# A change to a kernel

A Trainium2 kernel in raw Bass. Each change is traced through the code before it is run; then its result is given, and at the end why.

## The inputs

From the reference program:

~~~python
kernel_name = 'mk_perceiver_d2_seqx_r8_da69f1'
~~~

The reference program's inputs, by name, type and shape:

~~~text
x: float32 [2, 128, 128]
ctx_1024: float32 [2, 2048, 128]
mask_Bx1xSxS2_ff0: float32 [2, 1, 128, 2048]
L0_xattn_wq: float32 [128, 16, 8]
L0_xattn_wk: float32 [128, 16, 8]
L0_xattn_wv: float32 [128, 16, 8]
L0_xattn_wo: float32 [16, 8, 128]
L0_attn_W_dq: float32 [64, 128]
L0_attn_W_uq: float32 [128, 64]
L0_attn_W_dkv: float32 [64, 128]
L0_attn_W_uk: float32 [128, 64]
L0_attn_W_uv: float32 [128, 64]
L0_attn_W_o: float32 [128, 128]
L0_ffn_W: float32 [8, 128, 128]
L0_ffn_b: float32 [8, 128]
L0_ffn_logits: float32 [8]
L0_ffn_u: float32 [8]
L1_xattn_Wq: float32 [128, 128]
L1_xattn_Wk: float32 [128, 128]
L1_xattn_Wv: float32 [128, 128]
L1_xattn_Wo: float32 [128, 128]
L1_xattn_bo: float32 [128]
L1_attn_attn_w: float32 [384, 128]
L1_attn_attn_b: float32 [384]
L1_attn_out_w: float32 [128, 128]
L1_attn_out_b: float32 [128]
L1_ffn_router_weight: float32 [16, 128]
L1_ffn_e_bias: float32 [16]
L1_ffn_gate_w: float32 [16, 64, 128]
L1_ffn_up_w: float32 [16, 64, 128]
L1_ffn_down_w: float32 [16, 128, 64]
L1_ffn_sh_gate_w: float32 [128, 128]
L1_ffn_sh_up_w: float32 [128, 128]
L1_ffn_sh_down_w: float32 [128, 128]
~~~

## The kernel

This version passes the check below. Parts that the changes do not touch are left out, as marked.

~~~python
from contextlib import ExitStack
import numpy as np
import concourse.bass as bass
from concourse import mybir
F32 = mybir.dt.float32
BF16 = mybir.dt.bfloat16
U16 = mybir.dt.uint16
U32 = mybir.dt.uint32
I32 = mybir.dt.int32
ALU = mybir.AluOpType
ACT = mybir.ActivationFunctionType
AX = mybir.AxisListType
P = 128
B = 2
H = 16
HD = P // H
SK = 2048
NP = H // 2
NN = NP * B
KB = SK // P
PARTS = 3
# ... lines 22 to 26 left out
VP = 32
U = 4
E = 16
FB = E * 64 // P
FB1 = FB + 1
GROUPS = 4
SCALE = float(HD) ** -0.5
BIG = 3.0e38
BIGHALF = 2.0e38
EPS = 1e-5
ROUTED_SCALE = 2.5
# ... lines 38 to 53 stand in the diff
def perceiver_kernel(nc, packA, packB, packC, packR, packM, ffnW, ffnb, mask, ctxT, selq_d, rep_d, out):
    with ExitStack() as ctx:
        def sb(name, shape, dt=F32):
            return ctx.enter_context(nc.sbuf_tensor(name, shape, dt))
        sems = {}
        def S(name):
            if name not in sems:
                sems[name] = ctx.enter_context(nc.semaphore(name))
            return sems[name]
        bank = ctx.enter_context(nc.psum_tensor("bank", [P, 8, 512], F32))
        kscr = nc.dram_tensor("k_scratch", (2, B, PARTS, H, HD, SK), BF16, kind="Internal").ap()
        wA = sb("wA", [P, PK_A_W])
        wB = sb("wB", [P, PK_B_W])
        wC = sb("wC", [64, PK_C_W])
# ... lines 68 to 71 left out
        selq = sb("selq", [P, PARTS * NP * P], BF16)
        rep = sb("rep", [E, FB * P])
        ident_b = sb("ident_b", [P, P], BF16)
        two_ident = sb("two_ident", [P, 2, P])
# ... lines 76 to 78 left out
        kpair = [sb(f"kpair{i}", [P, SK], BF16) for i in range(U)]
        vpair = [sb(f"vpair{i}", [P, KB, VP]) for i in range(2)]
        q_f = sb("q_f", [P, B * P])
# ... lines 82 to 98 left out
        y0 = sb("y0", [P, B])
        yt = sb("yt", [P, B])
# ... lines 101 to 110 stand in the diff
        o_flat = sb("o_flat", [P, B, 512])
        s_mx = sb("s_mx", [P, 8, 4])
        s_rec = sb("s_rec", [P, B, H])
        att = sb("att", [P, B, P])
        attT = sb("attT", [P, B * P])
        w_g = sb("w_g", [P, P])
        w_gT = sb("w_gT", [P, P])
        k_effT = sb("k_effT", [64, P])
        v_eff = sb("v_eff", [64, P])
        wk_eff = sb("wk_eff", [P, P])
        wv_eff = sb("wv_eff", [P, P])
        gum = sb("gum", [1, 64])
# ... lines 123 to 125 left out
        flag_f = sb("flag_f", [P, 2])
        flag_i = sb("flag_i", [1, 1], I32)
        ones_col = sb("ones_col", [P, 1])
# ... lines 129 to 149 left out
        def B_(k, w=P):
            return wB[:, PK_B[k]:PK_B[k] + w]
        def C_(k):
            return wC[:, PK_C[k]:PK_C[k] + P]
        def R_(k, w=P):
            return wR[0:1, PK_R[k]:PK_R[k] + w]
        ident = A_("ident")
        ones_row = R_("ones")
        sel_o = B_("sel_o", 18).rearrange("p (a c) -> p a c", a=2)
        WK = [A_("wk0"), B_("wk1")]
        WV = [A_("wv0"), B_("wv1")]
        WQ = [A_("wq0"), B_("wq1")]
        WO = [A_("wo0"), B_("wo1")]
# ... lines 163 to 171 stand in the diff
            sp.dma_start(wA[:, :], packA).then_inc(S("in_A"), 16)
# ... lines 173 to 185 stand in the diff
                                     kparts[:, kp, b * SK:(b + 1) * SK]).then_inc(S(f"k_stored{b}"), 16)
            def load_k(l, p, b, u):
                for a in range(2):
                    row = a * HOFF
                    for kp in range(PARTS):
                        times = K_TIMES[kp]
                        src = kscr[l, b, kp, bass.ds(p * 2 + a, 1), :, :].rearrange("h d t -> (h d) t")
                        src = src.unsqueeze(0).to_broadcast([times, HD, SK])
                        sp.dma_start(kpair[u][row:row + times * HD, :], src).then_inc(S(f"k_loaded{u}"), 16)
                        row += times * HD
            def cross_k(l):
                for b in range(B):
                    sp.wait_ge(S(f"k_stored{b}"), 16 * PARTS * (l + 1))
                for n in range(3):
# ... lines 200 to 205 stand in the diff
                        load_k(l, i * 2 + (u + 3) // 2, (u + 3) % B, (u + 3) % U)
                sp.wait_ge(S("b_done"), 8 * (NN * l + 12))
                load_k(l, NP - 1, 1, 3)
            store_k(0)
            sp.wait_ge(S("k_ones"), U)
# ... lines 211 to 221 stand in the diff
            sp.wait_ge(S("out_done"), 16)
        @block.gpsimd
        def _(pool):
# ... lines 225 to 237 stand in the diff
            def prep_k(l, c):
                pool.wait_ge(S("k_mid"), 8 * l + c + 1)
                cols = slice(c * 512, (c + 1) * 512)
                pool.tensor_tensor(kparts[:, 2, cols], k_rest[c % 2][:, :], kparts[:, 1, cols], ALU.subtract) \
                    .then_inc(S("k_low"), 1)
            def cross_v(l):
                pool.wait_ge(S("v_copied"), 8 * (l + 1))
# ... lines 245 to 250 left out
                with pool.Fori(0, 4) as i:
                    for u in range(U):
                        W = KB * VW
                        src = vl[:, bass.ds(i * (U * W) + u * W, W)].rearrange("p (k w) -> p k w", w=VW)
                        one(i * U + u, src, u)
            def causal(l):
                for w in range(8):
                    pool.wait_ge(S("s_copied"), 8 * l + w + 1)
                    v = s_sb[:, w, :].rearrange("p (h k) -> p h k", h=4)
# ... lines 260 to 271 stand in the diff
            pool.wait_ge(S("v_pair"), NN)
# ... lines 273 to 285 stand in the diff
            norm("n5")
            for f in range(FB):
                pool.wait_ge(S("f_inner"), f + 1)
                pool.wait_ge(S("f_weight"), f // 2 + 1)
                pool.tensor_tensor(f_h[:, f, :], f_h[:, f, :], f_c[:, f, :], ALU.mult).then_inc(S("f_scaled"), 1)
        @block.scalar
        def _(act):
# ... lines 293 to 298 left out
            def copy(dst, src, scale=1.0):
                return act.activation(dst, src, ACT.Copy, scale=scale)
            def prep_k(l, c):
                k = 8 * l + c
                act.wait_ge(S("k_proj"), k + 1)
                if l and c % 4 == 0:
                    act.wait_ge(S(f"k_stored{c // 4}"), 16 * PARTS)
                copy(kparts[:, 0, c * 512:(c + 1) * 512], bank[:, k_bank(l, c), :]).then_inc(S("k_high"), 1)
            def prep_v(l, c):
                act.wait_ge(S("v_proj"), 8 * l + c + 1)
                b, kb = c // 4, (c % 4) * 4
                copy(v_all[l][:, :, b, kb:kb + 4, 0:16].rearrange("p a k w -> p k a w"),
                     bank[:, v_bank(l, c), :].rearrange("p (k a w) -> p k a w", k=4, a=NP)).then_inc(S("v_copied"), 1)
            def norm(ph):
                act.wait_ge(S(f"{ph}_xnTp"), 1)
                copy(xnT[:, :], bank[:, 0, 0:256]).then_inc(S(f"{ph}_xnT"), 1)
            def query(l):
                act.wait_ge(S("q_proj"), l + 1)
                copy(q_f[:, :], bank[:, 1, 0:256], SCALE).then_inc(S("q_f"), 1)
                act.wait_ge(S("q_f"), l + 1)
                copy(q_parts[:, 0, :], q_f[:, :]).then_inc(S("q_high"), 1)
            def cross(l):
# ... lines 321 to 330 left out
                def take_o(n, u):
                    act.wait_ge(S("pv_done"), n * 4 + (C_PV + 4 * g0))
                    copy(o_sb[(u + 1) % 2][:, :], bank[:, 7, 0:256]).then_inc(S("o_taken"), 1)
# ... lines 334 to 360 left out
                with act.Fori(0, 3) as i:
                    for v in range(1, U + 1):
                        body(i * U + v, v, True, True)
                for v in range(1, U):
                    n = 12 + v
                    body(n, v, n + 3 < NN, n + 1 < NN, n - 14 if n >= 14 else None)
# ... lines 367 to 375 stand in the diff
                copy(v32[:, :, :, 0:HD], bank[:, 3, 0:256].rearrange("p (b h d) -> p b h d", b=B, d=HD)) \
# ... lines 377 to 385 stand in the diff
                    copy(pT[:, w, :], bank[:, w % 2, :]).then_inc(S("p_copied1"), 1)
# ... lines 387 to 394 stand in the diff
                        p_copy(w - 5)
# ... lines 396 to 402 stand in the diff
            act.wait_ge(S("in_R"), 16)
            link(act.activation(gum[:, 0:8], R_("u", 8), ACT.Ln))
            act.activation(gum[:, 8:16], gum[:, 0:8], ACT.Ln, scale=-1.0).then_inc(S("gum_ln"), 1)
            act.wait_ge(S("gum_shift"), 1)
# ... lines 407 to 432 stand in the diff
            norm("n5")
            act.wait_ge(S("r_logits"), 1)
# ... lines 435 to 443 left out
            copy(combT[:, :], bank[0:E, 2, 0:256]).then_inc(S("combT"), 1)
# ... lines 445 to 451 left out
        def _(dve):
# ... lines 453 to 463 left out
            V.memset(ones_col[:, :], 1.0).then_inc(S("exp_done"), C_EXP)
            V.memset(r_gs[:, :, :], -BIG).then_inc(S("o_div"), C_DIV)
# ... lines 466 to 472 stand in the diff
                for b in range(B):
# ... lines 474 to 481 stand in the diff
                link(V.tensor_scalar(yt[:, :], yt[:, :], -0.5, 1.5, ALU.mult, ALU.add))
                link(V.tensor_tensor(rstd[:, :], yt[:, :], y0[:, :], ALU.mult))
# ... lines 484 to 489 stand in the diff
                dve.wait_ge(S("k_high"), k + 1)
                if k >= 2:
                    dve.wait_ge(S("k_low"), k - 1)
                V.tensor_tensor(k_rest[c % 2][:, :], bank[:, k_bank(l, c), :], kparts[:, 0, cols], ALU.subtract) \
                    .then_inc(S("k_rest1"), 1)
                dve.wait_ge(S("k_rest1"), k + 1)
                V.tensor_copy(kparts[:, 1, cols], k_rest[c % 2][:, :]).then_inc(S("k_mid"), 1)
            def query(l):
                dve.wait_ge(S("q_high"), l + 1)
                link(V.tensor_tensor(q_rest[:, :], q_f[:, :], q_parts[:, 0, :], ALU.subtract))
                link(V.tensor_copy(q_parts[:, 1, :], q_rest[:, :]))
                V.tensor_tensor(q_parts[:, 2, :], q_rest[:, :], q_parts[:, 1, :], ALU.subtract) \
                    .then_inc(S("q_split"), 1)
            def cross(l):
# ... lines 504 to 509 left out
                def rows(n, u):
# ... lines 511 to 519 left out
                def divide(n, off, b):
                    ps = bank[:, 6, 256:256 + 18].rearrange("p (a c) -> p a c", a=2)
                    dve.wait_ge(S("o_heads"), n + 16 * l)
                    V.reciprocal(o_rec[:, :], ps[:, :, HD]).then_inc(S("o_rec"), 1)
# ... lines 524 to 537 left out
                for n in range(3):
                    for w in range(4):
                        maxima(n, n, w)
                    if n < 2:
                        rows(n, n)
                with dve.Fori(0, 3) as i:
                    for v in range(1, U + 1):
                        body(i * U + v, v, i, True, True)
                for v in range(1, U):
                    n = 12 + v
# ... lines 548 to 555 stand in the diff
                link(last)
# ... lines 557 to 571 stand in the diff
                        .then_inc(S("s_max"), 1)
                def s_sub(w):
                    dve.wait_ge(S("s_max"), 8 * l + w + 1)
                    v = s_sb[:, w, :].rearrange("p (h k) -> p h k", h=4)
                    V.tensor_tensor(v, v, s_mx[:, w, :].unsqueeze(2).to_broadcast([P, 4, P]), ALU.subtract) \
                        .then_inc(S("s_sub"), 1)
                def p_copy(w):
                    dve.wait_ge(S("p_trans"), 8 * l + w + 1)
                    V.tensor_copy(pT[:, w, :], bank[:, w % 2, :]).then_inc(S("p_copied0"), 1)
# ... lines 581 to 589 stand in the diff
                    dve.wait_ge(S("o_back"), 2 * l + b + 1)
                    o = bank[:, 5 + b, :].rearrange("p (h w) -> p h w", w=VP)
                    link(V.reciprocal(s_rec[:, b, :], o[:, :, HD]))
                    V.tensor_tensor(att[:, b, :].rearrange("p (h d) -> p h d", h=H), o[:, :, 0:HD],
                                    s_rec[:, b, :].unsqueeze(2).to_broadcast([P, H, HD]), ALU.mult) \
                        .then_inc(S("att"), 1)
                dve.wait_ge(S("att"), 2 * l + 2)
                if l == 0:
                    link(V.tensor_tensor(x[:, :, :], att[:, :, :], x[:, :, :], ALU.add))
                else:
                    dve.wait_ge(S("att_out"), 1)
                    link(V.tensor_tensor(x[:, :, :], bank[:, 4, 0:256].rearrange("p (b d) -> p b d", b=B), x[:, :, :],
                                         ALU.add))
            dve.wait_ge(S("in_R"), 16)
# ... lines 604 to 646 stand in the diff
            self_attention(1)
            norm("n5")
            dve.wait_ge(S("r_exp"), 1)
            link(V.tensor_scalar(r_e[:, :, :], r_e[:, :, :], 1.0, None, ALU.add))
            link(V.reciprocal(r_sc[:, :, :], r_e[:, :, :]))
            link(V.tensor_tensor(r_scb[:, :, :], r_sc[:, :, :],
                                 bank[:, 1, 64:64 + E].unsqueeze(1).to_broadcast([P, B, E]), ALU.add))
            g4 = r_scb[:, :, :].rearrange("p b (g k) -> p (b g) k", k=4)
            V.tensor_tensor(r_six[:, :, 0:3], g4[:, :, 0:3], g4[:, :, 1:4], ALU.add)
            V.tensor_tensor(r_six[:, :, 3:5], g4[:, :, 0:2], g4[:, :, 2:4], ALU.add)
            link(V.tensor_tensor(r_six[:, :, 5:6], g4[:, :, 0:1], g4[:, :, 3:4], ALU.add))
# ... lines 658 to 683 left out
            V.tensor_tensor(comb[:, :, :], r_mr2[:, :, :], r_sum[:, :].unsqueeze(2).to_broadcast([P, B, E]),
                            ALU.mult).then_inc(S("comb"), 1)
            for f in range(FB1 + 1):
                if f < FB1:
# ... lines 688 to 690 left out
                    V.scalar_tensor_tensor(f_a[:, f % 2, :], f_t[:, f, :], 1.0, bank[:, 3 + f % 4, 0:256],
                                           ALU.add, ALU.mult).then_inc(S("f_silu"), 1)
                if f:
                    dve.wait_ge(S("f_silu"), f)
                    V.scalar_tensor_tensor(f_h[:, f - 1, :], f_a[:, (f - 1) % 2, :], 0.5,
                                           bank[:, 3 + (f - 1) % 4, 256:512], ALU.mult, ALU.mult) \
                        .then_inc(S("f_inner"), 1)
            for b in range(B):
                dve.wait_ge(S("down_done"), 1)
                V.tensor_tensor(x[:, b, :], bank[:, b, 0:P], x[:, b, :], ALU.add).then_inc(S("y_ready"), 1)
        @block.tensor
        def _(pe):
            T = nc.tensor
            def mm(out_, lhsT, rhs, start=True, stop=True, **kw):
                return T.matmul(out_, lhsT=lhsT, rhs=rhs, start=start, stop=stop, **kw)
            def prep_k(l, c):
# ... lines 707 to 719 stand in the diff
                last.then_inc(S("v_proj"), 1)
            def norm(ph):
                for b in range(B):
                    pe.wait_ge(S(f"{ph}_xn"), b + 1)
                    last = T.transpose(bank[:, 0, b * P:(b + 1) * P], xn[:, b, :], ident)
                last.then_inc(S(f"{ph}_xnTp"), 1)
                pe.wait_ge(S(f"{ph}_xnT"), 1)
            def query(l):
                mm(bank[:, 1, 0:256], WQ[l], xnT[:, :]).then_inc(S("q_proj"), 1)
            def cross(l, masked):
                g0 = NN * l
                def put(p_off, b, done, extra=None):
# ... lines 732 to 737 left out
                    last.then_inc(S(done), 1)
# ... lines 739 to 743 left out
                def a_unit(n, u, w):
                    if w == 0:
                        pe.wait_ge(S("qm_put"), n + (g0 + 1))
                        pe.wait_ge(S(f"k_loaded{u % U}"), (n - u % U) * 24 + 96 * (g0 // U + 1))
# ... lines 748 to 825 left out
                for k in range(4):
# ... lines 827 to 835 left out
                    if k < 3:
                        m, w = ahead[2 * k + 1]
# ... lines 838 to 843 stand in the diff
                for v in range(1, U):
                    n = 12 + v
# ... lines 846 to 848 left out
            def cross_out(l):
                pe.wait_ge(S("o_div"), 16 * (l + 1) + C_DIV)
                pe.wait_ge(S("max_done"), 4 * NN * (l + 1))
                if l == 0:
                    pe.wait_ge(S("k_rest1"), 8 + 3)
                for b in range(B):
# ... lines 855 to 888 stand in the diff
                        pe.wait_ge(S(f"p_copied{w % 2}"), 4 * l + w // 2)
                    for h in range(4):
                        last = T.transpose(bank[:, w % 2, h * P:(h + 1) * P], s_sb[:, w, h * P:(h + 1) * P], ident)
                    last.then_inc(S("p_trans"), 1)
                def values(w):
# ... lines 894 to 900 stand in the diff
                    pe.wait_ge(S("o_flat"), 2 * l + b + 1)
                    for g in range(4):
# ... lines 903 to 914 stand in the diff
                        transposes(w - 4)
                        if w >= 5:
# ... lines 917 to 920 left out
                if l:
                    pe.wait_ge(S("att"), 4)
                    for b in range(B):
                        last = T.transpose(bank[:, 3, b * P:(b + 1) * P], att[:, b, :], ident)
                    last.then_inc(S("attT_p"), 1)
                    pe.wait_ge(S("attT"), 1)
                    for b in range(B):
                        mm(bank[:, 4, b * P:(b + 1) * P], attT[:, b * P:(b + 1) * P], B_("aoT"), stop=False)
                        last = mm(bank[:, 4, b * P:(b + 1) * P], ones_row, R_("bout"), start=False)
                    last.then_inc(S("att_out"), 1)
            pe.wait_ge(S("in_A"), 16)
# ... lines 932 to 955 stand in the diff
            pe.wait_ge(S("m_zero"), 2)
            pe.wait_ge(S("v_copied"), 8)
            pe.wait_ge(S("idents"), 1)
            entries = pe.value_load(flag_i[0:1, 0:1], min_val=0, max_val=P * B * SK)
            with pe.If(entries > 0):
                cross(0, True)
# ... lines 962 to 984 stand in the diff
            cross_out(1)
            norm("n4")
            self_attention(1)
            norm("n5")
            for b in range(B):
                mm(bank[:, 1, b * E:(b + 1) * E], xnT[:, b * P:(b + 1) * P], B_("router", E))
            mm(bank[:, 1, 64:64 + E], ones_row, R_("ebias", E)).then_inc(S("r_logits"), 1)
# ... lines 992 to 1032 left out
def constants():
    one = np.uint16(0x3F80)
    selq = np.zeros((P, PARTS, NP, P), np.uint16)
    for h in range(H):
        for s, (_, qp) in enumerate(SLOTS):
            for d in range(HD):
                selq[h * HD + d, qp, h // 2, (h % 2) * HOFF + s * HD + d] = one
    sel_o = np.zeros((P, 2, 9), np.float32)
    for t in range(4):
        for a in range(2):
            for d in range(HD):
# ... lines 1044 to 1060 stand in the diff
                            f["L0_xattn_wv"].reshape(P, P), f["L0_xattn_wo"].reshape(P, P), ident], axis=1)
    aw = f["L1_attn_attn_w"].reshape(H, 3, HD, P)
    ab = f["L1_attn_attn_b"].reshape(H, 3, HD)
    aq, ak, av = (aw[:, i].reshape(P, P).T for i in range(3))
# ... lines 1065 to 1071 stand in the diff
                            f["L1_ffn_e_bias"], np.ones(P, np.float32)])[None, :]
    down = np.concatenate([f["L1_ffn_down_w"].transpose(0, 2, 1).reshape(E * 64, P), f["L1_ffn_sh_down_w"].T], axis=0)
    packM = np.concatenate([f["L1_ffn_gate_w"].reshape(E * 64, P).T, f["L1_ffn_sh_gate_w"].T,
                            f["L1_ffn_up_w"].reshape(E * 64, P).T, f["L1_ffn_sh_up_w"].T,
                            down.reshape(FB1, P, P).transpose(1, 0, 2).reshape(P, FB1 * P)], axis=1)
    ctxT = f["ctx_1024"].reshape(B * SK, P).T
    ins = dict(packA=packA, packB=packB, packC=packC, packR=packR, packM=packM, ffnW=f["L0_ffn_W"], ffnb=f["L0_ffn_b"],
               mask=f["mask_Bx1xSxS2_ff0"], ctxT=ctxT, selq_d=selq, rep_d=rep)
# ... lines 1080 to 1089 left out
~~~

## The check

Each version is built for the chip and then run in the instruction-level simulator with its race detector on. The run must end, and the outputs must be finite and agree with the reference within bounds. A version can fail by a data race, a semaphore race, a deadlock, NaN or inf, wrong values, a read of memory that it has not written, or a refusal by the build. The simulator fills memory that was never written with NaN and refuses most reads of bytes that still belong to an earlier tile.

## Change 1, to the kernel above

~~~diff
--- before.py
+++ after.py
@@ -38,16 +38,16 @@
 PK_A = dict(x=0, wq0=256, wk0=384, wv0=512, wo0=640, ident=768)
 PK_A_W = 896
 PK_B = dict(wk1=0, wv1=128, wq1=256, wo1=384, w_oT=512, w_uv=640, w_uk=704, aq=768, ak=896, av=1024,
-            aoT=1152, router=1280, hsel=1296, sel_o=1300, bq=1318, bk=1319)
-PK_B_W = 1320
+            aoT=1152, router=1280, hsel=1296, qsel=1300, sel_o=1304, bq=1322, bk=1323)
+PK_B_W = 1324
 PK_C = dict(w_dq=0, w_uqT=128, w_dkv=256)
 PK_C_W = 384
 PK_R = dict(u=0, logits=8, bo1=16, bv=144, bout=272, ebias=400, ones=416)
 PK_R_W = 544
 PK_M = dict(gate=0, up=1152, down=2304)
 PK_M_W = 3456
-K1_BANK = (0, 1, 2, 3, 4, 5, 4, 3)
-K1_UNIT = 2
+K1_BANK = (0, 1, 2, 3, 2, 3, 2, 3)
+SUB_POOL = (1, 3, 5)
 C_EXP = 4
 C_PV = 16
 C_DIV = 2
@@ -101,10 +101,9 @@
         rstd = sb("rstd", [P, B])
         xn = sb("xn", [P, B, P])
         xnT = sb("xnT", [P, B * P])
-        qT = sb("qT", [P, B * P])
-        kT = sb("kT", [P, B * P])
         dead_v = v_all[0][:, :, :, :, :].rearrange("p a b k w -> p (a b k w)")
         kexp = dead_v[:, 0:B * 4 * P].rearrange("p (b j k) -> p b j k", b=B, j=4)
+        qexp = dead_v[:, B * 4 * P + B * H * VP:2 * B * 4 * P + B * H * VP].rearrange("p (b g q) -> p b g q", b=B, g=4)
         v32 = dead_v[:, B * 4 * P:B * 4 * P + B * H * VP].rearrange("p (b h w) -> p b h w", b=B, h=H)
         s_sb = sb("s_sb", [P, 2 * 4, 512])
         pT = mask_s[:, :, :].rearrange("p b (w n) -> p (b w) n", n=512)
@@ -163,9 +162,9 @@
         def r_bank(k):
             return 2 if k % 2 else 7
         def k_bank(l, c):
-            return K1_BANK[c] if l else 6 + c % 2
+            return K1_BANK[c] if l else 4 + c % 4
         def v_bank(l, c):
-            return 7 if l else 4 + c % 2
+            return 7 - c % 2 if l else 2 + c % 2
         block = ctx.enter_context(nc.Block())
         @block.sync
         def _(sp):
@@ -173,13 +172,12 @@
             for c in range(4):
                 sp.dma_start(ctxT_s[:, c * 1024:(c + 1) * 1024], ctxT[:, c * 1024:(c + 1) * 1024]) \
                     .then_inc(S(f"in_ctx{c}"), 16)
-            sp.dma_start(selq[:, :].bitcast(U16), selq_d).then_inc(S("in_selq"), 16)
-            sp.dma_start(wB[:, :], packB).then_inc(S("in_B"), 16)
-            sp.dma_start(wC[:, :], packC).then_inc(S("in_C"), 16)
             for b in range(B):
                 sp.dma_start(mask_s[:, b, :], mask[b, 0, :, :]).then_inc(S("in_mask"), 16)
             def store_k(l):
                 for b in range(B):
+                    if l == 0 and b:
+                        sp.dma_start(selq[:, :].bitcast(U16), selq_d).then_inc(S("in_selq"), 16)
                     sp.wait_ge(S("k_low"), 8 * l + 4 * b + 4)
                     for kp in range(PARTS):
                         sp.dma_start(kscr[l, b, kp, :, :, :],
@@ -200,6 +198,9 @@
                     if l:
                         sp.wait_ge(S("b_done"), 8 * (NN * l + n - 3))
                     load_k(l, n // B, n % B, n)
+                    if l == 0 and n == 1:
+                        sp.dma_start(wB[:, :], packB).then_inc(S("in_B"), 16)
+                        sp.dma_start(wC[:, :], packC).then_inc(S("in_C"), 16)
                 with sp.Fori(0, 3) as i:
                     for u in range(U):
                         sp.wait_ge(S("b_done"), i * 32 + (8 * (NN * l + u) + 1))
@@ -211,11 +212,11 @@
             cross_k(0)
             sp.dma_start(wM[:, :], packM).then_inc(S("in_M"), 16)
             sp.dma_start(rep[:, :], rep_d).then_inc(S("in_M"), 16)
-            store_k(1)
             sp.wait_ge(S("idx"), 1)
             idx = sp.value_load(gidx[0:1, 0:1], min_val=0, max_val=7)
             sp.dma_start(wsel[:, :], ffnW[bass.ds(idx, 1), :, :]).then_inc(S("in_sel"), 16)
             sp.dma_start(bsel[:, :], ffnb[bass.ds(idx, 1), :]).then_inc(S("in_sel"), 16)
+            store_k(1)
             cross_k(1)
             sp.wait_ge(S("y_ready"), 2)
             sp.dma_start(out.rearrange("b t d -> t b d"), x).then_inc(S("out_done"), 16)
@@ -225,13 +226,8 @@
             pool.memset(mhalf[:, :], -0.5).then_inc(S("mhalf"), 1)
             for i in range(2):
                 pool.memset(vpair[i][:, :, :], 0.0).then_inc(S("v_zero"), 1)
-            for i in range(U):
+            for i in range(U // 2):
                 pool.memset(kpair[i][:, :], 1.0).then_inc(S("k_ones"), 1)
-            pool.wait_ge(S("in_A"), 16)
-            pool.tensor_copy(ident_b[:, :], ident)
-            for a in range(2):
-                last = pool.tensor_copy(two_ident[:, a, :], ident)
-            last.then_inc(S("idents"), 1)
             def norm(ph):
                 pool.wait_ge(S(f"{ph}_var"), 1)
                 pool.tensor_tensor(y0[:, :], ve[:, :], mhalf[:, :], ALU.pow).then_inc(S(f"{ph}_y0"), 1)
@@ -260,12 +256,20 @@
                     pool.affine_select(out=v, in_=v, compare_op=ALU.is_ge, fill=(-BIG if l == 0 else -10000.0),
                                        base=0, pattern=[[0, 4], [-1, P]], channel_multiplier=1) \
                         .then_inc(S("s_masked"), 1)
-                    if l == 0 and w == K1_UNIT:
-                        prep_k(1, 7)
+                    if w - 1 in SUB_POOL:
+                        pool.wait_ge(S("s_max"), 8 * l + w)
+                        v = s_sb[:, w - 1, :].rearrange("p (h k) -> p h k", h=4)
+                        pool.tensor_tensor(v, v, s_mx[:, w - 1, :].unsqueeze(2).to_broadcast([P, 4, P]),
+                                           ALU.subtract).then_inc(S("s_sub_pool"), 1)
             pool.wait_ge(S("mhalf"), 1)
             norm("n0")
             for c in range(8):
                 prep_k(0, c)
+            pool.wait_ge(S("in_A"), 16)
+            pool.tensor_copy(ident_b[:, :], ident)
+            for a in range(2):
+                last = pool.tensor_copy(two_ident[:, a, :], ident)
+            last.then_inc(S("idents"), 1)
             cross_v(0)
             for c in range(4):
                 prep_k(1, c)
@@ -273,13 +277,14 @@
             pool.memset(v32, 0.0).then_inc(S("v32_zero"), 1)
             pool.wait_ge(S("v32_zero"), 1)
             pool.memset(v32[:, :, :, HD:HD + 1], 1.0).then_inc(S("v32_ones"), 1)
+            norm("n1")
+            causal(0)
+            norm("n2")
             for c in range(4, 6):
                 prep_k(1, c)
-            norm("n1")
-            prep_k(1, 6)
-            causal(0)
-            norm("n2")
             norm("n3")
+            for c in range(6, 8):
+                prep_k(1, c)
             cross_v(1)
             norm("n4")
             causal(1)
@@ -367,9 +372,6 @@
                 take_o(NN, 0)
                 act.wait_ge(S("oT_p"), l + 1)
                 copy(oT[:, :], bank[:, 0, 0:256]).then_inc(S("oT"), 1)
-                if l == 0:
-                    for c in range(4, 7):
-                        prep_k(1, c)
             def self_attention(l):
                 act.wait_ge(S("v_self"), l + 1)
                 act.wait_ge(S("v32_ones"), 1)
@@ -377,9 +379,13 @@
                     .then_inc(S("v32"), 1)
                 def s_copy(w):
                     act.wait_ge(S("s_done"), 8 * l + w + 1)
-                    copy(s_sb[:, w, :], bank[:, 4 + w % 4, :]).then_inc(S("s_copied"), 1)
+                    copy(s_sb[:, w, :], bank[:, 4 + w % 3, :]).then_inc(S("s_copied"), 1)
                 def s_exp(w):
-                    act.wait_ge(S("s_sub"), 8 * l + w + 1)
+                    done = sum(k in SUB_POOL for k in range(w + 1))
+                    if w in SUB_POOL:
+                        act.wait_ge(S("s_sub_pool"), len(SUB_POOL) * l + done)
+                    else:
+                        act.wait_ge(S("s_sub"), (8 - len(SUB_POOL)) * l + w + 1 - done)
                     act.activation(s_sb[:, w, :], s_sb[:, w, :], ACT.Exp).then_inc(S("s_exp"), 1)
                 def p_copy(w):
                     act.wait_ge(S("p_trans"), 8 * l + w + 1)
@@ -387,8 +393,6 @@
                 for w in range(8 + 6):
                     if w < 8:
                         s_copy(w)
-                    if l == 0 and w == K1_UNIT:
-                        prep_k(1, 7)
                     if 3 <= w < 11:
                         s_exp(w - 3)
                     if w >= 6 and w % 2 == 0:
@@ -396,7 +400,7 @@
                     if w in (10, 13):
                         b = w // 13
                         act.wait_ge(S("pv_self"), 8 * l + 4 * b + 4)
-                        copy(o_flat[:, b, :], bank[:, 2 + 2 * b, :]).then_inc(S("o_flat"), 1)
+                        copy(o_flat[:, b, :], bank[:, 2 + b, :]).then_inc(S("o_flat"), 1)
                 if l:
                     act.wait_ge(S("attT_p"), 1)
                     copy(attT[:, :], bank[:, 3, 0:256]).then_inc(S("attT"), 1)
@@ -407,26 +411,33 @@
             act.activation(gum[:, 24:32], gum[:, 16:24], ACT.Exp).then_inc(S("gum_exp"), 1)
             act.wait_ge(S("gum_sum"), 1)
             act.activation(gum[:, 33:34], gum[:, 32:33], ACT.Ln).then_inc(S("gum_lse"), 1)
-            for c in range(2):
+            prep_k(0, 0)
+            norm("n0")
+            for c in range(1, 4):
                 prep_k(0, c)
-            norm("n0")
             query(0)
-            for c in range(2, 8):
+            for c in range(4, 8):
                 prep_k(0, c)
             for c in range(8):
                 prep_v(0, c)
             cross(0)
+            for c in range(2):
+                prep_v(1, c)
             norm("n1")
             self_attention(0)
-            for c in range(3):
+            for c in range(4, 6):
+                prep_k(1, c)
+            for c in range(2, 4):
                 prep_v(1, c)
             norm("n2")
-            for c in range(3, 6):
+            for c in range(6, 8):
+                prep_k(1, c)
+            for c in range(4, 6):
                 prep_v(1, c)
             norm("n3")
+            query(1)
             for c in range(6, 8):
                 prep_v(1, c)
-            query(1)
             cross(1)
             norm("n4")
             self_attention(1)
@@ -466,7 +477,18 @@
             V.memset(r_top[:, :, :], BIG)
             V.memset(r_top4[:, :, :], BIG).then_inc(S("pv_done"), C_PV)
             dve.wait_ge(S("pv_done"), C_PV)
-            def norm(ph, between=()):
+            def fold(step):
+                dve.wait_ge(S(f"fold{step}"), 1)
+                if step == 1:
+                    V.tensor_copy(w_g[:, :], bank[:, 4, 0:P])
+                    V.tensor_copy(w_gT[:, :], bank[:, 4, P:2 * P])
+                    V.tensor_copy(v_eff[:, :], bank[0:64, 4, 2 * P:3 * P]).then_inc(S("fold1_c"), 1)
+                elif step == 2:
+                    V.tensor_copy(wv_eff[:, :], bank[:, 5, 0:P])
+                    V.tensor_copy(k_effT[:, :], bank[0:64, 5, P:2 * P]).then_inc(S("fold2_c"), 1)
+                else:
+                    V.tensor_copy(wk_eff[:, :], bank[:, 4, 0:P]).then_inc(S("fold3_c"), 1)
+            def norm(ph, before=None, after=None):
                 for b in range(B):
                     last = V.bn_stats(st[:, b, :], x[:, b, :])
                 link(last)
@@ -474,8 +496,8 @@
                     last = V.bn_aggr(mv[:, b, :], st[:, b, :])
                 link(last)
                 V.tensor_scalar(ve[:, :], mv[:, :, 1], EPS, None, ALU.add).then_inc(S(f"{ph}_var"), 1)
-                for c in between:
-                    prep_k(1, c)
+                if before:
+                    before()
                 dve.wait_ge(S(f"{ph}_y0"), 1)
                 link(V.tensor_tensor(yt[:, :], y0[:, :], y0[:, :], ALU.mult))
                 link(V.tensor_tensor(yt[:, :], yt[:, :], ve[:, :], ALU.mult))
@@ -484,6 +506,8 @@
                 for b in range(B):
                     V.tensor_scalar(xn[:, b, :], x[:, b, :], mv[:, b, 0:1], rstd[:, b:b + 1],
                                     ALU.subtract, ALU.mult).then_inc(S(f"{ph}_xn"), 1)
+                if after:
+                    after()
             def prep_k(l, c):
                 k = 8 * l + c
                 cols = slice(c * 512, (c + 1) * 512)
@@ -548,8 +572,7 @@
                     body(n, v, 3, n + 2 < NN, n + 1 < NN, n - 14 if n >= 14 else None)
                 divide(NN, 16 * (NP - 1), 1)
                 if l == 0:
-                    for c in range(4, 6):
-                        prep_k(1, c)
+                    fold(1)
                 for b in range(B):
                     dve.wait_ge(S("o_out"), 2 * l + b + 1)
                     last = V.tensor_tensor(x[:, b, :], bank[:, 1 + b, 0:P], x[:, b, :], ALU.add)
@@ -557,15 +580,16 @@
             def self_attention(l):
                 bk, bq = (B_("bk", 1), B_("bq", 1)) if l else (0.0, 0.0)
                 for b in range(B):
+                    dve.wait_ge(S("q_self"), l + 1)
+                    q = bank[:, 1, b * P:(b + 1) * P].unsqueeze(1).to_broadcast([P, 4, P])
+                    V.scalar_tensor_tensor(qexp[:, b, :, :], q, bq,
+                                           B_("qsel", 4).unsqueeze(2).to_broadcast([P, 4, P]), ALU.add, ALU.mult) \
+                        .then_inc(S("qexp"), 1)
                     dve.wait_ge(S("k_self"), l + 1)
-                    V.scalar_tensor_tensor(kexp[:, b, :, :],
-                                           bank[:, 2, b * P:(b + 1) * P].unsqueeze(1).to_broadcast([P, 4, P]), bk,
+                    k = bank[:, 2, b * P:(b + 1) * P].unsqueeze(1).to_broadcast([P, 4, P])
+                    V.scalar_tensor_tensor(kexp[:, b, :, :], k, bk,
                                            B_("hsel", 4).unsqueeze(2).to_broadcast([P, 4, P]), ALU.add, ALU.mult) \
                         .then_inc(S("kexp"), 1)
-                    if b == 0:
-                        dve.wait_ge(S("q_self"), l + 1)
-                        V.tensor_scalar(qT[:, :], bank[:, 1, 0:256], bq, SCALE, ALU.add, ALU.mult) \
-                            .then_inc(S("qT"), 1)
                 def s_max(w):
                     dve.wait_ge(S("s_masked"), 8 * l + w + 1)
                     V.tensor_reduce(s_mx[:, w, :], s_sb[:, w, :].rearrange("p (h k) -> p h k", h=4), AX.X, ALU.max) \
@@ -581,9 +605,8 @@
                 for w in range(8 + 4):
                     if w < 8:
                         s_max(w)
-                        s_sub(w)
-                    if l == 0 and w == K1_UNIT:
-                        prep_k(1, 7)
+                        if w not in SUB_POOL:
+                            s_sub(w)
                     if w >= 4 and w % 2 == 0:
                         p_copy(w - 4)
                 for b in range(B):
@@ -604,43 +627,37 @@
             link(V.tensor_reduce(gum[:, 34:35], R_("logits", 8), AX.X, ALU.max))
             V.tensor_scalar(gum[:, 16:24], R_("logits", 8), gum[:, 34:35], None, ALU.subtract) \
                 .then_inc(S("gum_shift"), 1)
-            dve.wait_ge(S("gum_exp"), 1)
-            V.tensor_reduce(gum[:, 32:33], gum[:, 24:32], AX.X, ALU.add).then_inc(S("gum_sum"), 1)
+            for i in range(U // 2, U):
+                V.memset(kpair[i][:, :], 1.0).then_inc(S("k_ones"), 1)
+            def gum_sum():
+                dve.wait_ge(S("gum_exp"), 1)
+                V.tensor_reduce(gum[:, 32:33], gum[:, 24:32], AX.X, ALU.add).then_inc(S("gum_sum"), 1)
+            dve.wait_ge(S("in_A"), 16)
+            norm("n0", gum_sum)
             dve.wait_ge(S("gum_lse"), 1)
             link(V.tensor_scalar(gum[:, 36:44], gum[:, 16:24], gum[:, 33:34], None, ALU.subtract))
             dve.wait_ge(S("gum_ln"), 1)
             link(V.tensor_tensor(gum[:, 44:52], gum[:, 36:44], gum[:, 8:16], ALU.subtract))
             link(V.max(gum[:, 52:60], gum[:, 44:52]))
             V.max_index(gidx[:, :], gum[:, 52:60], gum[:, 44:52]).then_inc(S("idx"), 1)
-            dve.wait_ge(S("in_A"), 16)
-            norm("n0")
-            for c in range(2):
+            for c in range(4):
                 prep_k(0, c)
             query(0)
-            for c in range(2, 8):
+            for c in range(4, 8):
                 prep_k(0, c)
             dve.wait_ge(S("in_mask"), 32)
             mflat = mask_s[:, :, :].rearrange("p b t -> p (b t)")
             V.tensor_scalar(v_scratch(s_sb), mflat, 0.0, None, ALU.not_equal, ALU.add, accum_out=flag_f[:, 0:1]) \
                 .then_inc(S("flag_rows"), 1)
-            dve.wait_ge(S("fold1"), 1)
-            V.tensor_copy(w_g[:, :], bank[:, 2, 0:P])
-            V.tensor_copy(w_gT[:, :], bank[:, 2, P:2 * P])
-            V.tensor_copy(v_eff[:, :], bank[0:64, 2, 2 * P:3 * P]).then_inc(S("fold1_c"), 1)
-            dve.wait_ge(S("fold2"), 1)
-            V.tensor_copy(wv_eff[:, :], bank[:, 3, 0:P])
-            V.tensor_copy(k_effT[:, :], bank[0:64, 3, P:2 * P]).then_inc(S("fold2_c"), 1)
-            dve.wait_ge(S("fold3"), 1)
-            V.tensor_copy(wk_eff[:, :], bank[:, 2, 0:P]).then_inc(S("fold3_c"), 1)
             dve.wait_ge(S("flag_sum"), 1)
-            V.tensor_copy(flag_i[:, :], bank[0:1, 3, 0:1]).then_inc(S("flag"), 1)
+            V.tensor_copy(flag_i[:, :], bank[0:1, 1, 0:1]).then_inc(S("flag"), 1)
             cross(0)
-            norm("n1", (6,))
+            norm("n1", lambda: fold(2), lambda: fold(3))
             self_attention(0)
-            norm("n2")
+            norm("n2", lambda: prep_k(1, 4), lambda: prep_k(1, 5))
             dve.wait_ge(S("ff_out"), 1)
             link(V.tensor_tensor(x[:, :, :], bank[:, 1, 0:256].rearrange("p (b d) -> p b d", b=B), x[:, :, :], ALU.add))
-            norm("n3")
+            norm("n3", lambda: prep_k(1, 6), lambda: prep_k(1, 7))
             query(1)
             cross(1)
             norm("n4")
@@ -707,13 +724,14 @@
                 k = 8 * l + c
                 if l == 0:
                     pe.wait_ge(S(f"in_ctx{c // 2}"), 16)
-                if c >= 2:
-                    pe.wait_ge(S("k_rest1"), k - 1)
+                free = k - 1 if l else k - 3
+                if free > 0 and c >= (2 if l else 4):
+                    pe.wait_ge(S("k_rest1"), free)
                 mm(bank[:, k_bank(l, c), :], WK[l], ctxT_s[:, c * 512:(c + 1) * 512]).then_inc(S("k_proj"), 1)
             def prep_v(l, c):
                 k = 8 * l + c
-                if l or c >= 2:
-                    pe.wait_ge(S("v_copied"), k if l else k - 1)
+                if c >= 2:
+                    pe.wait_ge(S("v_copied"), k - 1)
                 for i in range(4):
                     last = mm(bank[:, v_bank(l, c), i * P:(i + 1) * P],
                               ctxT_s[:, c * 512 + i * P:c * 512 + (i + 1) * P], WV[l])
@@ -838,6 +856,7 @@
                         a_unit(m, m, w)
                 pe.wait_ge(S("qm_put"), g0 + 4)
                 put_exp(1, p_of(0, 1), 1)
+                pe.wait_ge(S("in_B"), 16)
                 with pe.Fori(0, 3) as i:
                     for v in range(1, U + 1):
                         body(i * U + v, v, i, True, True, True)
@@ -855,34 +874,42 @@
                     last = T.transpose(bank[:, 0, b * P:(b + 1) * P], onorm[:, b, :], ident)
                 last.then_inc(S("oT_p"), 1)
                 if l == 0:
-                    for c in range(4, 6):
-                        prep_k(1, c)
+                    pe.wait_ge(S("in_B"), 16)
+                    pe.wait_ge(S("in_C"), 16)
+                    mm(bank[:, 4, 0:P], C_("w_dq"), C_("w_uqT"))
+                    mm(bank[:, 4, P:2 * P], C_("w_uqT"), C_("w_dq"))
+                    mm(bank[0:64, 4, 2 * P:3 * P], B_("w_uv", 64), B_("w_oT")).then_inc(S("fold1"), 1)
                 pe.wait_ge(S("oT"), l + 1)
                 for b in range(B):
                     last = mm(bank[:, 1 + b, 0:P], oT[:, b * P:(b + 1) * P], WO[l], stop=(l == 0))
                     if l:
                         last = mm(bank[:, 1 + b, 0:P], ones_row, R_("bo1"), start=False)
                     last.then_inc(S("o_out"), 1)
+                if l == 0:
+                    pe.wait_ge(S("fold1_c"), 1)
+                    mm(bank[:, 5, 0:P], C_("w_dkv"), v_eff[:, :])
+                    mm(bank[0:64, 5, P:2 * P], B_("w_uk", 64), w_gT[:, :]).then_inc(S("fold2"), 1)
             def self_attention(l):
                 wq, wk, wv = (B_("aq"), B_("ak"), B_("av")) if l else (w_g[:, :], wk_eff[:, :], wv_eff[:, :])
-                mm(bank[:, 2, 0:256], wk, xnT[:, :]).then_inc(S("k_self"), 1)
                 mm(bank[:, 1, 0:256], wq, xnT[:, :]).then_inc(S("q_self"), 1)
                 if l == 0:
-                    pe.wait_ge(S("k_rest1"), 8 + 7)
+                    pe.wait_ge(S("fold3_c"), 1)
+                mm(bank[:, 2, 0:256], wk, xnT[:, :]).then_inc(S("k_self"), 1)
+                if l == 0:
+                    pe.wait_ge(S("k_rest1"), 8 + 4)
                 for b in range(B):
                     last = mm(bank[:, 3, b * P:(b + 1) * P], xnT[:, b * P:(b + 1) * P], wv, stop=(l == 0))
                     if l:
                         last = mm(bank[:, 3, b * P:(b + 1) * P], ones_row, R_("bv"), start=False)
                 last.then_inc(S("v_self"), 1)
-                pe.wait_ge(S("qT"), l + 1)
                 def scores(w):
                     b, g = w // 4, w % 4
-                    rows = slice(g * 32, (g + 1) * 32)
+                    pe.wait_ge(S("qexp"), 2 * l + b + 1)
                     pe.wait_ge(S("kexp"), 2 * l + b + 1)
-                    if w >= 4:
-                        pe.wait_ge(S("s_copied"), 8 * l + w - 3)
-                    mm(bank[:, 4 + g, :], qT[rows, b * P:(b + 1) * P],
-                       kexp[rows, b, :, :].rearrange("p j k -> p (j k)")).then_inc(S("s_done"), 1)
+                    if w >= 3:
+                        pe.wait_ge(S("s_copied"), 8 * l + w - 2)
+                    mm(bank[:, 4 + w % 3, :], qexp[:, b, g, :],
+                       kexp[:, b, :, :].rearrange("p j k -> p (j k)")).then_inc(S("s_done"), 1)
                 def transposes(w):
                     pe.wait_ge(S("s_exp"), 8 * l + w + 1)
                     if w >= 2:
@@ -894,7 +921,7 @@
                     b, g = w // 4, w % 4
                     pe.wait_ge(S(f"p_copied{w % 2}"), 4 * l + w // 2 + 1)
                     for t in range(4):
-                        last = mm(bank[t * 32:(t + 1) * 32, 2 + 2 * b, g * P:(g + 1) * P], v32[:, b, 4 * g + t, :],
+                        last = mm(bank[t * 32:(t + 1) * 32, 2 + b, g * P:(g + 1) * P], v32[:, b, 4 * g + t, :],
                                   pT[:, w, t * P:(t + 1) * P])
                     last.then_inc(S("pv_self"), 1)
                 def back(b):
@@ -903,12 +930,8 @@
                         last = T.transpose(bank[:, 5 + b, g * P:(g + 1) * P], o_flat[:, b, g * P:(g + 1) * P], ident)
                     last.then_inc(S("o_back"), 1)
                 for w in range(8 + 4):
-                    if w < 2:
-                        for g in range(4):
-                            scores(4 * w + g)
-                    if l == 0 and w == 0:
-                        pe.wait_ge(S("v32"), 1)
-                        prep_k(1, 7)
+                    if w < 8:
+                        scores(w)
                     if w >= 4:
                         if w == 4:
                             pe.wait_ge(S("v32"), l + 1)
@@ -932,24 +955,16 @@
             for c in range(2):
                 prep_k(0, c)
             norm("n0")
+            for c in range(2, 4):
+                prep_k(0, c)
             query(0)
-            for c in range(2, 8):
+            for c in range(4, 8):
                 prep_k(0, c)
             for c in range(8):
                 prep_v(0, c)
-            pe.wait_ge(S("in_B"), 16)
-            pe.wait_ge(S("in_C"), 16)
-            mm(bank[:, 2, 0:P], C_("w_dq"), C_("w_uqT"))
-            mm(bank[:, 2, P:2 * P], C_("w_uqT"), C_("w_dq"))
-            mm(bank[0:64, 2, 2 * P:3 * P], B_("w_uv", 64), B_("w_oT")).then_inc(S("fold1"), 1)
-            pe.wait_ge(S("fold1_c"), 1)
-            mm(bank[:, 3, 0:P], C_("w_dkv"), v_eff[:, :])
-            mm(bank[0:64, 3, P:2 * P], B_("w_uk", 64), w_gT[:, :]).then_inc(S("fold2"), 1)
-            pe.wait_ge(S("fold2_c"), 1)
-            mm(bank[:, 2, 0:P], C_("w_dkv"), k_effT[:, :]).then_inc(S("fold3"), 1)
-            pe.wait_ge(S("fold3_c"), 1)
+            pe.wait_ge(S("q_f"), 1)
             pe.wait_ge(S("flag_rows"), 1)
-            mm(bank[0:1, 3, 0:1], flag_f[:, 0:1], ones_col[:, :]).then_inc(S("flag_sum"), 1)
+            mm(bank[0:1, 1, 0:1], flag_f[:, 0:1], ones_col[:, :]).then_inc(S("flag_sum"), 1)
             pe.wait_ge(S("flag"), 1)
             pe.wait_ge(S("q_split"), 1)
             pe.wait_ge(S("in_selq"), 16)
@@ -962,23 +977,31 @@
             with pe.Else():
                 cross(0, False)
             cross_out(0)
-            prep_k(1, 6)
+            for c in range(2):
+                prep_v(1, c)
+            pe.wait_ge(S("fold2_c"), 1)
+            mm(bank[:, 4, 0:P], C_("w_dkv"), k_effT[:, :]).then_inc(S("fold3"), 1)
             norm("n1")
             self_attention(0)
-            for c in range(3):
-                prep_v(1, c)
+            for c in range(4, 6):
+                prep_k(1, c)
+            prep_v(1, 2)
+            pe.wait_ge(S("att"), 2)
+            prep_v(1, 3)
             norm("n2")
             pe.wait_ge(S("in_sel"), 32)
             for b in range(B):
                 mm(bank[:, 1, b * P:(b + 1) * P], xnT[:, b * P:(b + 1) * P], wsel[:, :], stop=False)
                 last = mm(bank[:, 1, b * P:(b + 1) * P], ones_row, bsel[:, :], start=False)
             last.then_inc(S("ff_out"), 1)
-            for c in range(3, 6):
+            for c in range(6, 8):
+                prep_k(1, c)
+            for c in range(4, 6):
                 prep_v(1, c)
             norm("n3")
+            query(1)
             for c in range(6, 8):
                 prep_v(1, c)
-            query(1)
             pe.wait_ge(S("q_split"), 2)
             pe.wait_ge(S("v_copied"), 16)
             cross(1, False)
@@ -1044,17 +1067,19 @@
                 sel_o[t * 32 + a * HD + d, a, d] = 1.0
             sel_o[t * 32 + 2 * HD, a, HD] = 1.0
     hsel = np.zeros((P, 4), np.float32)
+    qsel = np.zeros((P, 4), np.float32)
     for h in range(H):
         hsel[h * HD:(h + 1) * HD, h % 4] = 1.0
+        qsel[h * HD:(h + 1) * HD, h // 4] = SCALE
     rep = np.zeros((E, FB * P), np.float32)
     for e in range(E):
         rep[e, e * 64:(e + 1) * 64] = 1.0
-    return selq.reshape(P, PARTS * NP * P), sel_o.reshape(P, 18), hsel, rep
+    return selq.reshape(P, PARTS * NP * P), sel_o.reshape(P, 18), hsel, qsel, rep
 def kernel(**inp):
     import concourse.bacc as bacc
     from concourse.bass_utils import run_bass_kernel_spmd
     f = {k: np.ascontiguousarray(v) for k, v in inp.items()}
-    selq, sel_o, hsel, rep = constants()
+    selq, sel_o, hsel, qsel, rep = constants()
     x = f["x"]
     ident = np.eye(P, dtype=np.float32)
     packA = np.concatenate([x[0], x[1], f["L0_xattn_wq"].reshape(P, P), f["L0_xattn_wk"].reshape(P, P),
@@ -1065,7 +1090,7 @@
     bq, bk, bv = (ab[:, i].reshape(P) for i in range(3))
     packB = np.concatenate([f["L1_xattn_Wk"].T, f["L1_xattn_Wv"].T, f["L1_xattn_Wq"].T, f["L1_xattn_Wo"].T,
                             f["L0_attn_W_o"].T, f["L0_attn_W_uv"], f["L0_attn_W_uk"], aq, ak, av,
-                            f["L1_attn_out_w"].T, f["L1_ffn_router_weight"].T, hsel, sel_o,
+                            f["L1_attn_out_w"].T, f["L1_ffn_router_weight"].T, hsel, qsel, sel_o,
                             bq[:, None], bk[:, None]], axis=1)
     packC = np.concatenate([f["L0_attn_W_dq"], f["L0_attn_W_uq"].T, f["L0_attn_W_dkv"]], axis=1)
     packR = np.concatenate([f["L0_ffn_u"], f["L0_ffn_logits"], f["L1_xattn_bo"], bv, f["L1_attn_out_b"],
~~~

### Trace

1. Hunks in order.
 - Constants: `qsel` enters packB at 1300, `sel_o` moves to 1304, bq/bk to 1322/1323. `K1_BANK=(0,1,2,3,2,3,2,3)`; `SUB_POOL=(1,3,5)`.
 - SBUF: qT and kT go; `qexp` aliases dead_v at 2048..3072.
 - `k_bank(0)=4+c%4`; `v_bank` = 2+c%2 for layer 0, 7-c%2 for layer 1.
 - SP: selq, wB and wC load later; `store_k(1)` follows the wsel/bsel loads.
 - Pool: two kpair memsets, idents after prep_k(0), subtraction for units 1, 3, 5, prep_k(1,4..7) later.
 - ACT: score banks 4+w%3, s_exp counts, o_flat from 2+b, new prep order.
 - DVE: `fold(step)`, norm callbacks, qexp, two kpair memsets, gum order, flag from bank 1.
 - PE: prep waits, `in_B` wait in cross, folds after cross(0), 128-row scores, new order.
 - Host: qsel built and packed.

2. Does the pack agree? hsel 1296..1300, qsel 1300..1304, sel_o 18 wide to 1322, bq 1322, bk 1323, total 1324. The concatenation is `hsel, qsel, sel_o, bq, bk`. It agrees.

3. Do the new scores mean the same? `qexp[:,b,g,:]` is (q+bq)*SCALE where h//4==g, else 0; kexp keeps h%4==j. Summing 128 rows leaves head 4g+j, once scaled. Output is [128,512] fp32, one bank. `scalar_tensor_tensor` has one PSUM tensor and one SBUF tensor, legal for VectorE. qexp holds 1024 elements after kexp (0..1024) and v32 (1024..2048); v_all[0] has at least 8*2*16*16=4096. Its old reader, the pool in cross_v(0), reaches DVE through v_pair, the PV work and the o_div chain before q_self.

4. Layer 0 projections. PE chunk 4 reuses bank 4 with `free=k-3`=1, so k_rest1>=1; chunk 7 waits for 4, freeing bank 7. DVE reads after k_high, so ACT has read too. Values: chunk 2 waits v_copied>=1, chunk 7 waits >=6, each freeing its own bank. The flag matmul writes bank 1 after `pe.wait_ge(S("q_f"), 1)`, the end of the query's only PSUM read. Could cross(0) meet a K chunk still read in banks 4..7? flag_rows comes from DVE after all eight prep_k, and PE waits for it.

5. Start-up order. PE needs n0_xn after chunks 0 and 1; DVE's n0 needs y0 from pool and gum_exp from ACT. ACT issues gum_exp before prep_k(0,0); gum_sum releases gum_lse. No cycle. PE issues query after chunks 2 and 3, ACT reaches query after chunks 0..3, and DVE awaits q_high after the same four. k_ones gets two from pool and two from DVE; the only shown wait is for 4, so only all increments together meet it.

6. Late loads. wB is issued after load_k n=1, which for l=0 waits on nothing from b_done. PE then waits `in_B` before the Fori, ahead of the loop bodies. Does the peeled start read sel_o? Lines 827-835 are left out; the heads product belongs to a finished unit, so nothing printed shows an earlier read. in_C is waited before fold1. selq is issued before the b=1 wait, and PE waits in_selq.

7. Folds. PE writes bank 4 after o_div and max_done, where the old code wrote K chunk 4 into that bank. DVE runs fold(1) after divide(NN) and before waiting on o_out; PE issues fold1 before o_out and waits fold1_c afterwards. fold2 writes bank 5 and DVE takes it after n1_var. fold3 reuses bank 4 after fold2_c, which follows DVE's fold1 reads. PE then needs n1_xn, emitted before DVE's fold(3), and waits fold3_c only before k_self. q_self needs only w_g. No cycle.

8. Early prep_v(1,0) and (1,1) use banks 7 and 6, past the take_o and divide reads through o_div. Scores(2) writes bank 6 with no direct v_copied wait. Is ACT's read finished? The copy precedes ACT's n1 xnT copy, and PE waits n1_xnT; the Trainium skill's TensorE page calls ACT strict FIFO. The chain holds.

9. Self-attention banks. Scores w use 4,5,6,4,5,6,4,5; w=3 waits s_copied>=8l+1, w=7 waits 8l+5, freeing unit 4's bank 5. Transposes(1) overwrites bank 1 at PE trip 5, after scores(4) waited qexp 2l+2. values(0) writes bank 2 on that trip, after kexp 2l+2. values(4) writes bank 3 at trip 9, after the v32 wait at trip 4. back writes banks 5 and 6 behind o_flat, which ACT issues after s_copy(7). v_self's bank 3 was K chunk 3's: the wait is k_rest1>=12, exactly chunk 3. In l=1 attT reuses bank 3 after att>=4, behind o_flat.

10. Split subtraction. Pool trip 2 masks unit 2, then waits s_max 8l+2 and subtracts unit 1; trip 6 handles unit 5. s_max itself waits s_masked, so pool's mask write is complete before pool rereads it. That orders these two Pool instructions on the same unit. ACT: w=0 needs s_sub 5l+1, w=2 needs 5l+2, w=7 needs 5l+5; w=1,3,5 need pool 3l+1, 3l+2, 3l+3. Counts match.
 Any cycle? At trip 6 ACT takes s_copy(6), s_exp(3), then p_copy(1). s_exp(3) needs pool trip 4, which needs s_max(3) of DVE trip 3. p_copy(1) needs transposes(1) of PE trip 5, and values(1) follows on PE trip 6. DVE trip 4 needs p_trans 1, from PE trip 4 after s_exp(0) of ACT trip 3. All point backwards.

11. Layer 1 chunks 4..7. PE chunk 4 in bank 2 follows self-attention, where o_flat is done. DVE in n2 emits var, then chunk 4 (k_high 13, k_low 11), then y0, xn, chunk 5 (k_low 12). Pool has k_low 12 already. Pool n2 needs only var; then it makes k_low 13, 14. In n3 DVE chunk 6 wants k_low 13 and chunk 7 wants 14: present. PE chunk 6 waits k_rest1>=13, chunk 7 >=14. prep_v(1,3) writes bank 6 after `att` 2, DVE's last read of back(1). prep_v(1,2) uses bank 7, untouched by self-attention. ACT's order of k4, k5, v2, v3, n2, k6, k7, v4, v5, n3, query, v6, v7 matches PE's.

12. Is the SP swap safe? ff_out needs wsel; chunks 6 and 7 come after ff on DVE, so store_k(1)'s k_low>=16 could not precede wsel. The new order loads wsel first. idx comes early from DVE. ACT's layer 1 overwrite of kparts still waits k_stored at c=0 and 4.

13. Entry to cross(1): banks 2, 3 are read by DVE chunks 6, 7, before query(1) on DVE; PE waits q_split 2. Banks 6, 7 are closed by v_copied 16. Bank 1's ff read precedes n3_xn.

14. Nothing traced leaves an open fault. The riskiest new access is scores(2) into bank 6 behind prep_v(1,1), closed by `pe.wait_ge(S(f"{ph}_xnT"), 1)` with ACT's FIFO order. The remaining doubt lies in the left-out lines of cross. The forecast is a pass.

Verdict before the run: it passes the check (chance of passing: 85 in 100).

### Result

The version passed the check.

## Why change 1 passed

A near version deadlocked:

~~~text
DeadlockException: Deadlock detected!
simulate(): machine quiescent with 58 timeline(s) still parked — deadlock:
  core 0 I-1276: parked on SemWait { wait: SyncWait { sync_type: semaphore, id: 158, ant_name: Some("k_proj"), wait_mode: sem_ge_imm, wait_value: Some(15), wait_reg: None }, receive_overhead_ns: 8 }
  core 0 I-2211: parked on SemWait { wait: SyncWait { sync_type: semaphore, id: 235, ant_name: Some("ff_out"), wait_mode: sem_ge_imm, wait_value: Some(1), wait_reg: None }, receive_overhead_ns: 7 }
[cut]
~~~

From that version to this one:

~~~diff
--- before.py
+++ after.py
@@ -213,9 +213,9 @@
             sp.dma_start(wM[:, :], packM).then_inc(S("in_M"), 16)
             sp.dma_start(rep[:, :], rep_d).then_inc(S("in_M"), 16)
-            store_k(1)
             sp.wait_ge(S("idx"), 1)
             idx = sp.value_load(gidx[0:1, 0:1], min_val=0, max_val=7)
             sp.dma_start(wsel[:, :], ffnW[bass.ds(idx, 1), :, :]).then_inc(S("in_sel"), 16)
             sp.dma_start(bsel[:, :], ffnb[bass.ds(idx, 1), :]).then_inc(S("in_sel"), 16)
+            store_k(1)
             cross_k(1)
             sp.wait_ge(S("y_ready"), 2)
~~~

The easiest place to break is the order on SP between `store_k(1)` and the `wsel`/`bsel` loads. `store_k(1)` waits `k_low` for 12, then 16. Value 16 needs layer 1 chunk 7.

After this change, PE issues chunks 6 and 7 only after `pe.wait_ge(S("in_sel"), 32)` and the `ff_out` matmuls. DVE reaches them in `norm("n3", ...)`, after `dve.wait_ge(S("ff_out"), 1)`. With `store_k(1)` first, SP waits for `k_low` 16, chunks 6 and 7 wait for `in_sel`, and SP alone can issue the loads that raise it.

The near version's message fits. I-1276 is parked on `k_proj` 15, which is `k + 1` for chunk 6 (8+6+1), likely ACT. I-2211 is parked on `ff_out` 1, likely DVE. The SP and PE waits are not among the printed lines; the code places them at `k_low` 16 and `in_sel` 32.

Here both loads are issued first and need only `idx`, which DVE raises during start-up. In the kernel before the change `store_k(1)` could stand first, because chunks 4 to 7 were made by the end of `self_attention(0)`, with no need of `wsel`. The rule comes from the code: a queue must not block on work that needs a load behind it.

The trace in hindsight. The forecast was right. Step 12 decided it: `store_k(1)` needs `k_low` 16, chunks 6 and 7 follow the `ff_out` wait, and `wsel` must load first. It named the near version's cycle without its message. 

Recounted: `k_low` 13 and 14 before chunks 6 and 7 on DVE, `s_sub` 5l+5 at unit 7 and `s_sub_pool` 3l+3 at unit 5 all match. The closing step ranked `scores(2)` into bank 6 as riskiest, while the near run shows the SP order to be the fragile place.

Step 3's chain through `cross`, step 6's first read of `sel_o` and the `values` calls of step 9 rest partly on left-out lines. The pass settles them in the simulator only, and there only on the path that it ran; on the chip they are not run.

To carry over. When a change moves the work that raises a semaphore to a point behind another load's consumer, check every queue that waits for that semaphore before issuing that load. Here that means following `k_low` 16 back through `ff_out` and `in_sel` to SP.
